# A change to a kernel

A Trainium2 kernel in raw Bass. Each change is traced through the code before it is run; then its result is given, and at the end why.

## The inputs

From the reference program:

~~~python
kernel_name = 'mk_rec_standalone_d1_rec_r8_a6d737'
_drawn_inputs = setup_inputs
def setup_inputs(seed: int=0):
    np.random.seed(seed)
    _w = jnp.asarray
    def _rec_inputs():
        import jax
        import jax.numpy as jnp
        _rk = jax.random.key(seed)
        r_x = -0.000112629 + 1.00026 * jax.random.normal(jax.random.fold_in(_rk, 1), (1024, 50, 300), jnp.float32)
        r_label_embedding = -1.64977e-06 + 0.999867 * jax.random.normal(jax.random.fold_in(_rk, 2), (1024, 200, 300), jnp.float32)
        return (r_x, r_label_embedding)
    r_x, r_label_embedding = _rec_inputs()
    def _L0_rec_setup():
        import jax, jax.numpy as jnp
        import numpy as np
        E, U, C, T, N, B, K = (300, 300, 4, 8, 50, 512, 200)
        P = E * (E - 1) // 2
        PAD = jnp.float32(-2 ** 32 + 1)
        def _attn_pool(x, mask, w_a, b_a, w_b):
            score = jnp.exp((x @ w_a + b_a) @ w_b)
            score = jnp.where(mask == 0, PAD, score)
            p = jax.nn.softmax(score, axis=1)
            return jnp.einsum('bne,bn->be', x, p[..., 0])
        key = jax.random.key(seed)
        ks = jax.random.split(key, 20)
        s = 0.02
        return {'x': jax.random.normal(ks[0], (B, N, E), jnp.float32), 'label_embedding': jax.random.normal(ks[1], (B, K, U), jnp.float32), 'w1': jax.random.normal(ks[2], (E, T), jnp.float32) * s, 'b1': jnp.zeros((T,), jnp.float32), 'w2': jax.random.normal(ks[3], (T, 1), jnp.float32) * s, 'w3': jax.random.normal(ks[4], (E, T), jnp.float32) * s, 'b3': jnp.zeros((T,), jnp.float32), 'w4': jax.random.normal(ks[5], (T, 1), jnp.float32) * s, 'w5': jax.random.normal(ks[6], (2 * E, E), jnp.float32) * s, 'b5': jnp.zeros((E,), jnp.float32), 'w6': jax.random.normal(ks[7], (E, E), jnp.float32) * s, 'b6': jnp.zeros((E,), jnp.float32), 'w7': jax.random.normal(ks[8], (P, E), jnp.float32) * s, 'b7': jnp.zeros((E,), jnp.float32), 'w8': jax.random.normal(ks[9], (2 * E, U), jnp.float32) * s, 'b8': jnp.zeros((U,), jnp.float32), 'v': jax.random.uniform(ks[10], (E, C), jnp.float32)}
    _L0_rec_all = _L0_rec_setup()
    _L0_rec_in = {k: v for k, v in _L0_rec_all.items() if k in ('w1', 'b1', 'w2', 'w3', 'b3', 'w4', 'w5', 'b5', 'w6', 'b6', 'w7', 'b7', 'w8', 'b8', 'v')}
    del _L0_rec_all
    return {'r_x': r_x, 'r_label_embedding': r_label_embedding, 'L0_rec_w1': _L0_rec_in['w1'], 'L0_rec_b1': _L0_rec_in['b1'], 'L0_rec_w2': _L0_rec_in['w2'], 'L0_rec_w3': _L0_rec_in['w3'], 'L0_rec_b3': _L0_rec_in['b3'], 'L0_rec_w4': _L0_rec_in['w4'], 'L0_rec_w5': _L0_rec_in['w5'], 'L0_rec_b5': _L0_rec_in['b5'], 'L0_rec_w6': _L0_rec_in['w6'], 'L0_rec_b6': _L0_rec_in['b6'], 'L0_rec_w7': _L0_rec_in['w7'], 'L0_rec_b7': _L0_rec_in['b7'], 'L0_rec_w8': _L0_rec_in['w8'], 'L0_rec_b8': _L0_rec_in['b8'], 'L0_rec_v': _L0_rec_in['v']}
def setup_inputs(seed=0):
    import zlib
    import numpy as np
    out = dict(_drawn_inputs(seed))
    spreads = {'L0_rec_b1': (0.0, 0.8),
     'L0_rec_b3': (0.0, 0.8),
     'L0_rec_b5': (0.0, 0.1),
     'L0_rec_b6': (0.0, 0.1),
     'L0_rec_b7': (0.0, 0.1),
     'L0_rec_b8': (0.0, 0.1)}
    factors = {'L0_rec_w1': 8.0, 'L0_rec_w2': 8.0, 'L0_rec_w3': 8.0, 'L0_rec_w4': 8.0}
    for name, (base, spread) in spreads.items():
        noise = np.random.default_rng([zlib.crc32(name.encode()), seed]).standard_normal(out[name].shape)
        drawn = base * np.exp(spread * noise) if base else spread * noise
        out[name] = jnp.asarray(drawn.astype(out[name].dtype))
    for name, factor in factors.items():
        out[name] = (out[name] * factor).astype(out[name].dtype)
    return out
~~~

## The kernel

This version passes the check below. Parts that the changes do not touch are left out, as marked.

~~~python
from contextlib import ExitStack
import concourse.bass as bass
from concourse import mybir
F32 = mybir.dt.float32
U32 = mybir.dt.uint32
BF16 = mybir.dt.bfloat16
F32R = mybir.dt.float32r
ALU = mybir.AluOpType
ACT = mybir.ActivationFunctionType
AX = mybir.AxisListType
P = 128
PAD = float(-2 ** 32 + 1)
def rec_kernel(nc, x, label, w1, b1, w2, w3, b3, w4, w5, b5, w6, b6, w7, b7, w8, b8, v, out):
    B, N, E = x.shape
    K = label.shape[1]
    HID = w1.shape[1]
    VC = v.shape[1]
    PAIRS = E * (E - 1) // 2
    NBT = B // P
    CHUNKS = [(c * P, min(P, E - c * P)) for c in range((E + P - 1) // P)]
    NCH = len(CHUNKS)
    UB = P // 2
    T = N // 2
    NS = B // UB
    XSLOTS = 3
    XPRE, XBODY, XLOOPS = 4, 6, 2
    XPOST = NS - XPRE - XBODY * XLOOPS
    MAX_AT, NORM_AT = 3, 12
    EXP_AT, OUT_AT = 3, 11
    ACT_STEPS = (13, 24)
    FOLD_AT = 13
    PE_STEPS = (3, 7)
    HALVES = ((0, (T + 1) // 2), ((T + 1) // 2, T))
    DG, AG = 4, 2
    DGS, AGS = -(-T // DG), -(-T // AG)
    assert DGS % 2 == 1 and AGS % 2 == 1 and XBODY % 6 == 0 and XPRE % 2 == 0
    KB = 13
    BLK = P * KB
    NBLK = (PAIRS + BLK - 1) // BLK
    LASTP = (PAIRS - (NBLK - 1) * BLK) // KB
    assert LASTP * KB == PAIRS - (NBLK - 1) * BLK
    TB = 3
    BODY = 2 * TB
    LOOPS = (NBLK - 1) // BODY
    REST = NBLK - BODY * LOOPS
    assert NBLK % 2 == 1 and NBLK % TB == 0 and REST % 2 == 1
    GROUPS = [(0, 3), (3, 3), (6, 2)]
    NB = max(n for _, n in GROUPS)
    WC = 4
    SPLIT = (3, 2, 1)
    PAIRS_BY = 11
    OUT8_BY = 6
    KNEXT = 10
    LR = 10
    LC = K // LR
    LSLOTS = 5
# ... lines 57 to 59 left out
    with ctx:
        def sb(name, shape, dt=F32):
            return ctx.enter_context(nc.sbuf_tensor(name, shape, dt))
        def sem(name):
            return ctx.enter_context(nc.semaphore(name))
# ... lines 65 to 67 left out
        xslot = [stream[:, 0:T * E], stream[:, T * E:2 * T * E], w7ring[:, 0:T * E]]
        xslot = [a.rearrange("p (t e) -> p t e", e=E) for a in xslot]
# ... lines 70 to 75 left out
        def take(cols, end):
            at[0] += cols
            assert at[0] <= end
            return cross[:, at[0] - cols:at[0]]
        def weights_half(h, end):
            n = HALVES[h][1] - HALVES[h][0]
            return take(n * P, end).rearrange("p (t h b) -> p t h b", t=n, h=2)
# ... lines 83 to 92 left out
        w5sb = take(2 * NCH * E, 2 * NB * BLK).rearrange("p (c e) -> p c e", e=E)
        ubc = take(2 * (E + 1), 2 * NB * BLK).rearrange("p (h e) -> p h e", h=2)
        onehot = take(UB, 2 * NB * BLK)
        cT = [sb(f"cT{k}", [P, NB * P]) for k in range(TB)]
        cHL = [sb(f"cHL{k}", [P, 2, NB * P], F32R) for k in range(TB)]
        wHL = [sb(f"wHL{k}", [P, 2, WC * E], F32R) for k in range(2)]
        score = sb("score", [P, NB, K])
# ... lines 100 to 104 left out
        w6nat, w6T = setup[:, 0:NCH * E], setup[:, NCH * E:2 * NCH * E]
        w5T = setup[:, 0:2 * NCH * E].rearrange("p (h c e) -> p h c e", h=2, c=NCH)
        w6nat, w6T = (a.rearrange("p (c e) -> p c e", e=E) for a in (w6nat, w6T))
        w8a = h_all[:, 0:NCH, :]
        w68 = h_all[:, NCH:2 * NCH, :]
        bcol = sb("bcol", [P, 2, NCH])
        gcol = sb("gcol", [P, NBLK, KB])
        ident = sb("ident", [P, P])
        ones = sb("ones", [P, P])
        brow = sb("brow", [P, E])
        B_OUT, B5, B8, B7 = range(4)
# ... lines 116 to 120 left out
        small = sb("small", [P, XSLOTS, 2, 3 * T + 8])
        w1T = flat[0:HID, 0:3, :].rearrange("p a e -> p (a e)")[:, 0:2 * (E + 1)].rearrange(
            "p (h e) -> p h e", h=2)
        vT = products[0:VC].rearrange("p a b e -> p (a b e)")[:, 0:2 * E].bitcast(F32)
        w2sb = sb("w2sb", [HID, 2])
        gflat = nc.dram_tensor("g_flat", [1, PAIRS], F32, kind="Internal").ap()
        dots = [small[:, k, :, 0:T] for k in range(XSLOTS)]
        expo = [small[:, k, :, T:2 * T] for k in range(XSLOTS)]
        prob = [small[:, k, :, 2 * T:3 * T] for k in range(XSLOTS)]
        maxi = [small[:, k, :, 3 * T:3 * T + 1] for k in range(XSLOTS)]
# ... lines 131 to 136 left out
        bank = [ctx.enter_context(nc.psum_tensor(f"bank{k}", [P, 512], F32)) for k in range(8)]
        acc = bank[0:NB]
        turned = bank[3:3 + TB]
        side = bank[6:8]
        absolutes = bank[2:6]
        small_in = sem("small_in")
        w_in = sem("w_in")
        consts = sem("consts")
        vconsts = sem("vconsts")
        set_mm = sem("set_mm")
        set_ev = sem("set_ev")
        g_stored = sem("g_stored")
        g_in = sem("g_in")
        x_in = [sem(f"x_in{k}") for k in range(XSLOTS)]
        half_used = sem("half_used")
        dots_done = sem("dots_done")
        abs_done = sem("abs_done")
        exp_done = sem("exp_done")
        max_done = sem("max_done")
        prob_raw = sem("prob_raw")
        prob_done = sem("prob_done")
        weights_done = sem("weights_done")
        pool_out = sem("pool_out")
        fold_mm = sem("fold_mm")
        fold_ev = sem("fold_ev")
# ... lines 162 to 181 left out
        STEPS = (1, 2)
        CH_BT = sum(STEPS)
        SMALL_LOADS = 3 * 2 + 2 + 2
        W_LOADS = 5 * 2 + 3 + 2 * NCH
        FOLD = 6 * NCH + 1
        def at_tile(t, m):
            return t[:, m, :] if isinstance(m, int) else t[:, bass.ds(m, 1), :].rearrange("p o e -> p (o e)")
# ... lines 189 to 194 left out
            def __init__(self, i, k):
                self.i, self.k = i, k
                self.n = i * XBODY + k
                self.slot, self.half = k % XSLOTS, k % 2
                self.m = i * (XBODY // 2) + k // 2
                self.landed = (i * (XBODY // XSLOTS) + (k // XSLOTS + 1)) * 16
                self.first = isinstance(i, int) and k == 0
                self.second = isinstance(i, int) and k == 1
            def prev(self, d):
                return Tile(self.i, self.k - d)
        def chain_under(tile):
            if tile.half:
                return [(tile.m, 0, 0)]
            return [] if tile.first else [(tile.prev(1).m, 1, step) for step in range(STEPS[1])]
        def pooling_tiles(eng):
            for k in range(XPRE):
                yield Tile(0, k)
            with eng.Fori(0, XLOOPS) as i:
                for k in range(XPRE, XPRE + XBODY):
                    yield Tile(i, k)
            for k in range(NS - XPOST, NS):
                yield Tile(0, k)
        def split_chunk(g, k):
            return k // WC if k // WC < SPLIT[g] else None
# ... lines 219 to 221 left out
        def _(sp):
            def rows_in(dst, src, s):
                full = E // P
                sp.dma_start(dst[:, 0:full, :], src[0:full * P, :].rearrange("(c p) n -> p c n", p=P)).then_inc(s, 16)
                sp.dma_start(dst[0:E - full * P, full, :], src[full * P:E, :]).then_inc(s, 16)
# ... lines 227 to 239 left out
            for k, b in ((B5, b5), (B8, b8), (B7, b7)):
                sp.dma_start(brow[32 * k:32 * k + 1, :], row(b)).then_inc(w_in, 16)
            for k, b in enumerate((b5, b6)):
                for c, (o, n) in enumerate(CHUNKS):
                    sp.dma_start(bcol[0:n, k, c:c + 1], col(b)[o:o + n, :],
                                 allow_slow_non_contiguous=True).then_inc(w_in, 16)
            for n in range(1, XSLOTS):
                sp.dma_start(xslot[n], x_v[n]).then_inc(x_in[n], 16)
            sp.wait_ge(set_ev, 5 + NCH)
            share = -(-(E - 1) // (NS - XSLOTS))
            for n in range(XSLOTS, NS):
                sp.wait_ge(half_used, 2 * (n - XSLOTS + 1))
                sp.dma_start(xslot[n % XSLOTS], x_v[n]).then_inc(x_in[n % XSLOTS], 16)
                for i in range((n - XSLOTS) * share, min((n - XSLOTS + 1) * share, E - 1)):
                    sp.dma_start(gflat[:, row_start[i]:row_start[i + 1]],
                                 gram[i % P:i % P + 1, i // P, i + 1:E]).then_inc(g_stored, 16)
            sp.wait_ge(g_stored, 16 * (E - 1))
            sp.wait_ge(consts, 1)
            full = (NBLK - 1) * BLK
            sp.dma_start(gcol[:, 0:NBLK - 1, :],
                         gflat[:, 0:full].rearrange("o (n p k) -> p (o n) k", p=P, k=KB)).then_inc(g_in, 16)
            sp.dma_start(gcol[0:LASTP, NBLK - 1, :],
                         gflat[:, full:PAIRS].rearrange("o (p k) -> (o p) k", k=KB)).then_inc(g_in, 16)
# ... lines 263 to 277 left out
            def step(ins):
                ki[0] += 1
                ins.then_inc(consts, 1)
                pool.wait_ge(consts, ki[0])
# ... lines 282 to 306 left out
        def _(pe):
            pe.wait_ge(consts, 6)
            pe.wait_ge(small_in, 16 * SMALL_LOADS)
            for hd in range(2):
                for c, (o, n) in enumerate(CHUNKS):
                    mm = pe.transpose(bank[2 + hd][0:HID, o:o + n], w1nat[0:n, hd, c, :], ident[0:n, 0:n])
                mm.then_inc(set_mm, 1)
            for c, (o, n) in enumerate(CHUNKS):
                mm = pe.transpose(bank[4][0:VC, o:o + n], vnat[0:n, c, :], ident[0:n, 0:n])
            mm.then_inc(set_mm, 1)
            pe.wait_ge(set_ev, 3)
            pe.wait_ge(vconsts, 3)
            for hd in range(2):
                pe.matmul(bank[6 + hd][:, 0:E + 1], w2bc[:, hd, :], w1T[:, hd, :],
                          start=True, stop=True).then_inc(set_mm, 1)
            for c, (o, n) in enumerate(CHUNKS):
                pe.matmul(bank[2 + c][0:n, 0:E], vT[:, o:o + n], vT, start=True, stop=True).then_inc(set_mm, 1)
            def tturn(dst, src):
                for c, (o, n) in enumerate(CHUNKS):
                    mm = pe.transpose(dst[0:n, c * P:(c + 1) * P], src[:, o:o + n], ident[:])
                return mm
            def spread_row(dst, k):
                o = 32 * k
                return pe.matmul(dst[:, 0:E], ones[o:o + 1, :], brow[o:o + 1, :], start=True, stop=False)
            def rows_mm(dst, lhs, rhs, bias, nlhs):
                mm = spread_row(dst, bias)
                for q in range(nlhs):
                    n = CHUNKS[q % NCH][1]
                    mm = pe.matmul(dst[:, 0:E], lhs(q)[0:n, :], rhs[0:n, q, :], start=False, stop=(q == nlhs - 1))
                return mm
            def chain(m, s, step):
                if step == 0:
                    pe.wait_ge(pool_out, m * 2 + s + 1)
                pe.wait_ge(chain_ev, m * CH_BT + s + step)
                dst = side[step % 2]
                if step == 0:
                    mm = tturn(dst, flat[:, s, :])
                else:
                    pools = lambda q: turnT[:, q % NCH, q // NCH, :]
                    rows_mm(dst, pools, w5sb, B5, 2 * NCH)
                    mm = rows_mm(side[0], pools, w568, B_OUT, 2 * NCH)
                mm.then_inc(chain_mm, 1)
            pe.wait_ge(w_in, 16 * W_LOADS)
            pe.wait_ge(set_ev, 5 + NCH)
            fold = bank[0:2] + bank[6:8]
            steps = iter(range(FOLD))
            def fold_step(made):
                j = next(steps)
                if max(made, j - len(fold) + 1) > 0:
                    pe.wait_ge(fold_ev, max(made, j - len(fold) + 1))
                return fold[j % len(fold)]
            for c, (o, n) in enumerate(CHUNKS):
                dst = fold_step(0)
                for q, (oq, nq) in enumerate(CHUNKS):
                    mm = pe.transpose(dst[0:n, oq:oq + nq], w6nat[0:nq, q, o:o + n], ident[0:nq, 0:nq])
                mm.then_inc(fold_mm, 1)
            for q, (oq, nq) in enumerate(CHUNKS):
                dst = fold_step(NCH)
                for c, (o, n) in enumerate(CHUNKS):
                    mm = pe.matmul(dst[0:nq, 0:E], w6T[0:n, c, oq:oq + nq], w8a[0:n, c, :],
                                   start=(c == 0), stop=(c == NCH - 1))
                mm.then_inc(fold_mm, 1)
            for hd in range(2):
                for c, (o, n) in enumerate(CHUNKS):
                    dst = fold_step(0)
                    for q, (oq, nq) in enumerate(CHUNKS):
                        mm = pe.transpose(dst[0:n, oq:oq + nq], w5sb[0:nq, hd * NCH + q, o:o + n],
                                          ident[0:nq, 0:nq])
                    mm.then_inc(fold_mm, 1)
            for hd in range(2):
                for q, (oq, nq) in enumerate(CHUNKS):
                    dst = fold_step(4 * NCH)
                    for c, (o, n) in enumerate(CHUNKS):
                        mm = pe.matmul(dst[0:nq, 0:E], w5T[0:n, hd, c, oq:oq + nq], w68[0:n, c, :],
                                       start=(c == 0), stop=(c == NCH - 1))
                    mm.then_inc(fold_mm, 1)
            dst = fold_step(2 * NCH)
            pe.matmul(dst[0:1, 0:E], ones[32 * B8:32 * B8 + 1, 0:1], brow[32 * B8:32 * B8 + 1, :],
                      start=True, stop=False)
            for k, w in ((0, w68), (1, w8a)):
                for c, (o, n) in enumerate(CHUNKS):
                    mm = pe.matmul(dst[0:1, 0:E], bcol[0:n, k, c:c + 1], w[0:n, c, :], start=False,
                                   stop=(k == 1 and c == NCH - 1))
            mm.then_inc(fold_mm, 1)
            pe.wait_ge(fold_ev, FOLD)
            for tile in pooling_tiles(pe):
                steps = chain_under(tile)
                if not tile.first and not tile.second:
                    pe.wait_ge(pool_out, tile.n - 1)
                for h, (t0, t1) in enumerate(HALVES):
                    pe.wait_ge(weights_done, tile.n * 2 + (h + 1))
                    for t in range(t0, t1):
# ... lines 399 to 401 left out
                            chain(*steps.pop(0))
                    mm.then_inc(half_used, 1)
                assert not steps
            for step in range(STEPS[1]):
                chain(NBT - 1, 1, step)
            loads = [0, 0]
            for g, (b0, nb) in enumerate(GROUPS):
                blk0, tile0 = g * NBLK, g * NBLK * KB
                def turn(blk, k):
                    if k == 0:
                        pe.wait_ge(c_ready, blk[0] + (blk0 + blk[1] + 1))
                    q = (tile0 + blk[1] * KB + k) % TB
                    for b in range(nb):
                        mm = pe.transpose(turned[q][:, b * P:(b + 1) * P],
                                          cblk[(blk0 + blk[1]) % 2][:, b, k:BLK:KB], ident[:])
                    mm.then_inc(turned_done, 1)
                def contract(blk, i, k, landed, np_):
                    slot, q = (blk0 + blk) % 2, (tile0 + blk * KB + k) % TB
                    last = blk == NBLK - 1 and k == KB - 1
# ... lines 421 to 460 left out
                def tile_step(i, blk, k, landed, np_):
                    ahead = blk * KB + k + 2
                    if not isinstance(i, int) or ahead < NBLK * KB:
                        turn((i * BODY, ahead // KB), ahead % KB)
                    contract(blk, i, k, landed, np_)
# ... lines 466 to 491 left out
        def _(act):
            def cp(dst, src):
                return nc.scalar.activation(dst, src, ACT.Copy)
            def absolute(tile, t):
                grp, r = t // AG, t % AG
                if r == 0 and not (tile.first and grp < 2):
                    act.wait_ge(abs_done, tile.n * AGS + (grp - 1))
                ins = nc.scalar.activation(absolutes[(tile.half + grp) % 2 * AG + r][:, 0:E],
                                           xslot[tile.slot][:, t, :], ACT.Abs,
                                           accum_out=absum[:, tile.slot, t:t + 1])
                if r == AG - 1 or t == T - 1:
                    ins.then_inc(abs_done, 1)
            def exps(tile):
                act.wait_ge(dots_done, (tile.n + 1) * (2 * DGS))
                for hd in range(2):
                    ins = nc.scalar.activation(expo[tile.slot][:, hd, :], dots[tile.slot][:, hd, :], ACT.Exp,
                                               bias=ubc[:, hd, E:E + 1])
                ins.then_inc(exp_done, 1)
            def softexp(tile):
                k = tile.slot
                act.wait_ge(max_done, tile.n + 1)
                for hd in range(2):
                    ins = nc.scalar.activation(prob[k][:, hd, :], expo[k][:, hd, :], ACT.Exp,
                                               bias=nmax[k][:, hd, :], accum_out=part[k][:, hd, :])
                ins.then_inc(prob_raw, 1)
            def turned_out(dst3, src):
                cp(dst3[:, 0:NCH - 1], src[:, 0:(NCH - 1) * P].rearrange("p (c b) -> p c b", b=P))
                n = CHUNKS[-1][1]
                return cp(dst3[0:n, NCH - 1], src[0:n, (NCH - 1) * P:NCH * P])
            def pools_turned(src, s):
                for c, (_, n) in enumerate(CHUNKS):
                    ins = cp(turnT[0:n, c, :, s * UB:(s + 1) * UB],
                             src[0:n, c * P:(c + 1) * P].rearrange("p (h b) -> p h b", h=2))
                return ins
            def chain_out(m, s, step):
                act.wait_ge(chain_mm, m * CH_BT + (s + step + 1))
                src = side[step % 2]
                if step == 0:
                    ins = pools_turned(src, s)
                else:
                    cp(at_tile(h_all, m), src[:, 0:E])
                    ins = cp(at_tile(out8, m), side[0][:, 0:E])
                ins.then_inc(chain_ev, 1)
            def pools_out(m, s):
                act.wait_ge(half_used, m * 4 + (2 * s + 2))
                cp(flat[:, s, :], bank[s][:, 0:E]).then_inc(pool_out, 1)
            def fold_outs():
                fold = bank[0:2] + bank[6:8]
                places = [w6T[0:n, c, :] for c, (_, n) in enumerate(CHUNKS)]
                places += [w68[0:n, c, :] for c, (_, n) in enumerate(CHUNKS)]
                places += [w5T[0:n, hd, c, :] for hd in range(2) for c, (_, n) in enumerate(CHUNKS)]
                places += [w568[0:n, hd * NCH + c, :] for hd in range(2) for c, (_, n) in enumerate(CHUNKS)]
                places += [brow[32 * B_OUT:32 * B_OUT + 1, :]]
                for j, place in enumerate(places):
                    act.wait_ge(fold_mm, j + 1)
                    cp(place, fold[j % len(fold)][0:place.shape[0], 0:E]).then_inc(fold_ev, 1)
                    yield
            full = (NBLK - 1) * BLK
            w7_v = w7[0:full, :].rearrange("(n p k) e -> n p (k e)", p=P, k=KB)
            w7_last = w7[full:PAIRS, :].rearrange("(p k) e -> p (k e)", k=KB)
            def load(slot, blk):
                act.dma_start(w7blk[slot], w7_v[blk] if isinstance(blk, int) else
                              w7_v[bass.ds(blk, 1)].rearrange("o p c -> (o p) c")).then_inc(w7_in[slot], 16)
            def load_last(slot):
                cut = LASTP // 16 * 16
                act.dma_start(w7blk[slot][0:cut], w7_last[0:cut]).then_inc(w7_in[slot], 16)
                act.dma_start(w7blk[slot][cut:LASTP], w7_last[cut:LASTP]).then_inc(w7_in[slot], 16)
            act.wait_ge(set_ev, 5 + NCH)
            fold_out = fold_outs()
            for tile in pooling_tiles(act):
                before = [] if tile.first else [tile.prev(1)]
                chains = chain_under(before[0]) if before else []
                if before:
                    exps(before[0])
                act.wait_ge(x_in[tile.slot], tile.landed)
                for t in range(T):
                    absolute(tile, t)
                    if tile.first and t >= FOLD_AT or tile.second and EXP_AT < t <= EXP_AT + FOLD - (T - FOLD_AT):
                        next(fold_out)
                    if t == EXP_AT and before:
                        softexp(before[0])
                    if t == OUT_AT and before and not before[0].first:
                        pools_out(tile.prev(2).m, tile.half)
                    if t in ACT_STEPS and chains:
                        chain_out(*chains.pop(0))
                assert not chains
            exps(Tile(0, NS - 1))
            softexp(Tile(0, NS - 1))
            pools_out(NBT - 1, 0)
            load(0, 0)
            for step in chain_under(Tile(0, NS - 1)):
                chain_out(*step)
            pools_out(NBT - 1, 1)
            for step in range(STEPS[1]):
                chain_out(NBT - 1, 1, step)
            act.wait_ge(g_in, 32)
            loads = [0, 0]
            for g, (b0, nb) in enumerate(GROUPS):
                blk0, tile0, used = g * NBLK, g * NBLK * KB, g * (NBLK - 1)
                s0, s1 = blk0 % 2, (blk0 + 1) % 2
                def scaled(tiles, blk, k, gblk, np_):
                    act.wait_ge(turned_done, tiles + (tile0 + blk * KB + k + 1))
                    q = (tile0 + blk * KB + k) % TB
                    dst = cT[q] if split_chunk(g, k) is None else cHL[q][:, 0]
                    nc.scalar.activation(dst[0:np_, 0:nb * P], turned[q][0:np_, 0:nb * P], ACT.Copy,
                                         scale=gblk[0:np_, k:k + 1]).then_inc(cT_done, 1)
                def w7_high(i, blk, chunk, landed, np_=P):
                    c = chunks0[g] + blk * SPLIT[g] + chunk
                    if chunk == 0:
                        act.wait_ge(w7_in[(blk0 + blk) % 2], landed)
                    if c > 0:
                        act.wait_ge(split_used, i * (BODY * SPLIT[g]) + c)
                    nc.scalar.activation(wHL[c % 2][0:np_, 0, :],
                                         w7blk[(blk0 + blk) % 2][0:np_, chunk * WC * E:(chunk + 1) * WC * E],
                                         ACT.Copy).then_inc(wH_done, 1)
                def w7_highs(i, blk, k, landed, np_=P, np_next=P):
                    if k % WC == 1 and k // WC + 1 < SPLIT[g]:
                        w7_high(i, blk, k // WC + 1, None, np_)
                    if k == KNEXT and landed is not None:
                        w7_high(i, blk + 1, 0, landed, np_next)
# ... lines 612 to 649 left out
        def _(dve):
            nc.vector.memset(ones[:], 1.0).then_inc(vconsts, 1)
            nc.vector.memset(padv[:], PAD).then_inc(vconsts, 1)
            dve.wait_ge(small_in, 16 * SMALL_LOADS)
            nc.vector.tensor_copy(w2bc, w2sb[:].unsqueeze(2).to_broadcast([HID, 2, P])).then_inc(vconsts, 1)
            for hd in range(2):
                dve.wait_ge(set_mm, hd + 1)
                nc.vector.tensor_copy(w1T[:, hd, 0:E], bank[2 + hd][0:HID, 0:E]).then_inc(set_ev, 1)
            dve.wait_ge(set_mm, 3)
            nc.vector.tensor_copy(vT, bank[4][0:VC, 0:E]).then_inc(set_ev, 1)
            for hd in range(2):
                dve.wait_ge(set_mm, 4 + hd)
                nc.vector.tensor_copy(ubc[:, hd, :], bank[6 + hd][:, 0:E + 1]).then_inc(set_ev, 1)
            for c, (o, n) in enumerate(CHUNKS):
                dve.wait_ge(set_mm, 6 + c)
                nc.vector.tensor_copy(gram[0:n, c, :], bank[2 + c][0:n, 0:E]).then_inc(set_ev, 1)
            dve.wait_ge(set_ev, 5 + NCH)
            SWAP = [q ^ 1 for q in range(32)]
            def score_row(tile, q):
                hd, t = q // T, q % T
                grp, r = hd * DGS + t // DG, t % DG
                if r == 0 and not (tile.first and grp < 2):
                    dve.wait_ge(dots_done, tile.n * (2 * DGS) + (grp - 1))
                ins = nc.vector.scalar_tensor_tensor(
                    out=products[:, grp % 2, r, :], in0=xslot[tile.slot][:, t, :], scalar=1.0,
                    in1=ubc[:, hd, 0:E], op0=ALU.mult, op1=ALU.mult,
                    accum_out=dots[tile.slot][:, hd, t:t + 1])
                if r == DG - 1 or t == T - 1:
                    ins.then_inc(dots_done, 1)
            LINKS = 8
            def linked(ins, n, j):
                ins.then_inc(link, 1)
                dve.wait_ge(link, n * LINKS + j)
            def carry():
                nc.vector.memset(tick[:], 0.0)
            def maxima(n, k):
                dve.wait_ge(exp_done, n + 1)
                dve.wait_ge(abs_done, (n + 1) * AGS)
                linked(nc.vector.tensor_scalar(masked[:, k, :], absum[:, k, :], 0.0, None, ALU.is_equal), n, 1)
                carry()
                for hd in range(2):
                    ins = nc.vector.copy_predicated(expo[k][:, hd, :], masked[:, k, :].bitcast(U32),
                                                    padv[:].to_broadcast([P, T]))
                linked(ins, n, 2)
                linked(nc.vector.tensor_reduce(maxi[k], expo[k], AX.X, ALU.max), n, 3)
                carry()
                linked(nc.vector.stream_shuffle(maxo[k], maxi[k], SWAP), n, 4)
                linked(nc.vector.tensor_tensor(maxi[k], maxi[k], maxo[k], ALU.max), n, 5)
                nc.vector.tensor_scalar(nmax[k], maxi[k], -1.0, None, ALU.mult).then_inc(max_done, 1)
            def normalise(n, k):
                dve.wait_ge(prob_raw, n + 1)
                carry()
                linked(nc.vector.stream_shuffle(parto[k], part[k], SWAP), n, 6)
                linked(nc.vector.tensor_tensor(total[k], part[k], parto[k], ALU.add), n, 7)
                linked(nc.vector.reciprocal(recip[k], total[k]), n, 8)
                nc.vector.tensor_tensor(prob[k], prob[k], recip[k].to_broadcast([P, 2, T]),
                                        ALU.mult).then_inc(prob_done, 1)
            for tile in pooling_tiles(dve):
                dve.wait_ge(x_in[tile.slot], tile.landed)
                for q in range(2 * T):
                    score_row(tile, q)
                    if not tile.first and q == MAX_AT:
                        maxima(tile.prev(1).n, tile.prev(1).slot)
# ... lines 713 to 716 left out
            def label_row(m, j, q):
                c, r = q // LR, q % LR
                row_in = lslot[c % LSLOTS][:, r, :]
                if r == 0:
                    dve.wait_ge(l_in[c % LSLOTS], m * (16 * LC // LSLOTS) + 16 * (c // LSLOTS + 1))
                ins = nc.vector.scalar_tensor_tensor(
                    out=row_in, in0=row_in, scalar=1.0, in1=out8[:, m, :], op0=ALU.mult, op1=ALU.mult,
                    accum_out=score[:, j, q:q + 1])
                if r == LR - 1:
                    ins.then_inc(l_used, 1)
            def rows_of(blk):
                lo, hi = blk * BLK, min((blk + 1) * BLK, PAIRS)
                return [(i, max(lo, row_start[i]), min(hi, row_start[i + 1])) for i in range(E - 1)
                        if max(lo, row_start[i]) < min(hi, row_start[i + 1])]
# ... lines 731 to 748 left out
            def w7_low(g, blk, chunk, np_):
                c = chunks0[g] + blk * SPLIT[g] + chunk
                dve.wait_ge(wH_done, c + 1)
                wb = wHL[c % 2]
                nc.vector.tensor_tensor(wb[0:np_, 1, :],
                                        w7blk[(g * NBLK + blk) % 2][0:np_, chunk * WC * E:(chunk + 1) * WC * E],
                                        wb[0:np_, 0, :].bitcast(F32), ALU.subtract).then_inc(wL_done, 1)
            def cross_low(g, blk, k, np_):
                nb = GROUPS[g][1]
                t = g * NBLK * KB + blk * KB + k
                dve.wait_ge(cT_done, t + 1)
                nc.vector.scalar_tensor_tensor(
                    out=cHL[t % TB][0:np_, 1, 0:nb * P], in0=turned[t % TB][0:np_, 0:nb * P],
                    scalar=gcol[0:np_, blk, k:k + 1], in1=cHL[t % TB][0:np_, 0, 0:nb * P].bitcast(F32),
                    op0=ALU.mult, op1=ALU.subtract).then_inc(cL_done, 1)
# ... lines 764 to 769 left out
            def load_of(g, blk):
                nb = GROUPS[g][1]
                pairs = sum(min(nb * (60 + (z - a) / 2), 60 + nb * (z - a))
                            for _, a, z in rows_of((blk + 1) % NBLK))
                if g + 1 == len(GROUPS) and blk + 1 == NBLK:
                    pairs = 0
                return SPLIT[g] * (60 + WC * E) + SPLIT[g] * WC * (120 + nb * P) + pairs
# ... lines 777 to 825 left out
_ORDER = ["r_x", "r_label_embedding"] + ["L0_rec_" + n for n in
          ("w1", "b1", "w2", "w3", "b3", "w4", "w5", "b5", "w6", "b6", "w7", "b7", "w8", "b8", "v")]
def kernel(**inputs):
# ... lines 829 to 833 left out
    for name in _ORDER:
        a = np.ascontiguousarray(inputs[name])
        arrays[f"in_{name}"] = a
        args.append(nc.dram_tensor(f"in_{name}", a.shape, mybir.dt.from_np(a.dtype), kind="ExternalInput").ap())
    users, labels = inputs["r_label_embedding"].shape[:2]
    args.append(nc.dram_tensor("scores", (users, labels), F32, kind="ExternalOutput").ap())
# ... lines 840 to 843 left out
~~~

## The check

Each version is built for the chip and then run in the instruction-level simulator with its race detector on. The run must end, and the outputs must be finite and agree with the reference within bounds. A version can fail by a data race, a semaphore race, a deadlock, NaN or inf, wrong values, a read of memory that it has not written, or a refusal by the build. The simulator fills memory that was never written with NaN and refuses most reads of bytes that still belong to an earlier tile. The race detector takes semaphore waits and drains, with what follows from them, as order. Queue order serves between TensorE's matmuls and transposes, except in the row-tile case below; on another engine it does not order a compute instruction's write after an earlier compute instruction's read, whatever the distance. It also counts as data races, when nothing orders them, two engines on one PSUM bank and 32-partition quadrant, reads included; two matmuls from different row tiles of one tiling mode into one bank and quadrant; and two Pool instructions in which different Q7 cores both read or both write the same 16 partitions, the cores being counted from each operand's start partition. A wait on an engine's compute instruction covers its earlier compute instructions. Most reads of SBUF or PSUM bytes last written under another tensor's name are refused, padding included.

## Change 1, to the kernel above

~~~diff
--- before.py
+++ after.py
@@ -26,14 +26,17 @@
     XPRE, XBODY, XLOOPS = 4, 6, 2
     XPOST = NS - XPRE - XBODY * XLOOPS
     MAX_AT, NORM_AT = 3, 12
-    EXP_AT, OUT_AT = 3, 11
-    ACT_STEPS = (13, 24)
+    EXP_AT, OUT_AT = 3, 5
+    TURN_AT, LATE_AT = 18, 4
     FOLD_AT = 13
     PE_STEPS = (3, 7)
+    TPE = 4
+    TDV = T - TPE
+    TURNED_AT = (6, 8, 10, 12)
     HALVES = ((0, (T + 1) // 2), ((T + 1) // 2, T))
-    DG, AG = 4, 2
-    DGS, AGS = -(-T // DG), -(-T // AG)
-    assert DGS % 2 == 1 and AGS % 2 == 1 and XBODY % 6 == 0 and XPRE % 2 == 0
+    DG, AG = 4, 1
+    DGS, AGS = -(-TDV // DG), -(-T // AG)
+    assert TPE % 2 == 0 and AGS % 2 == 1 and XBODY % 6 == 0 and XPRE % 2 == 0
     KB = 13
     BLK = P * KB
     NBLK = (PAIRS + BLK - 1) // BLK
@@ -93,6 +96,8 @@
         w5sb = take(2 * NCH * E, 2 * NB * BLK).rearrange("p (c e) -> p c e", e=E)
         ubc = take(2 * (E + 1), 2 * NB * BLK).rearrange("p (h e) -> p h e", h=2)
         onehot = take(UB, 2 * NB * BLK)
+        rowT = take(2 * NCH * P, 2 * NB * BLK).rearrange("p (k c) -> p k c", k=2)
+        ucol = take(2 * NCH, 2 * NB * BLK)
         cT = [sb(f"cT{k}", [P, NB * P]) for k in range(TB)]
         cHL = [sb(f"cHL{k}", [P, 2, NB * P], F32R) for k in range(TB)]
         wHL = [sb(f"wHL{k}", [P, 2, WC * E], F32R) for k in range(2)]
@@ -124,7 +129,7 @@
         vT = products[0:VC].rearrange("p a b e -> p (a b e)")[:, 0:2 * E].bitcast(F32)
         w2sb = sb("w2sb", [HID, 2])
         gflat = nc.dram_tensor("g_flat", [1, PAIRS], F32, kind="Internal").ap()
-        dots = [small[:, k, :, 0:T] for k in range(XSLOTS)]
+        dots = [small[:, k, :, 0:TDV] for k in range(XSLOTS)]
         expo = [small[:, k, :, T:2 * T] for k in range(XSLOTS)]
         prob = [small[:, k, :, 2 * T:3 * T] for k in range(XSLOTS)]
         maxi = [small[:, k, :, 3 * T:3 * T + 1] for k in range(XSLOTS)]
@@ -138,7 +143,9 @@
         acc = bank[0:NB]
         turned = bank[3:3 + TB]
         side = bank[6:8]
-        absolutes = bank[2:6]
+        absolutes = bank[2:4]
+        turning = bank[4:6]
+        SCORES = 384
         small_in = sem("small_in")
         w_in = sem("w_in")
         consts = sem("consts")
@@ -151,6 +158,9 @@
         half_used = sem("half_used")
         dots_done = sem("dots_done")
         abs_done = sem("abs_done")
+        row_turned = sem("row_turned")
+        rowT_out = sem("rowT_out")
+        row_scored = sem("row_scored")
         exp_done = sem("exp_done")
         max_done = sem("max_done")
         prob_raw = sem("prob_raw")
@@ -245,7 +255,7 @@
                                  allow_slow_non_contiguous=True).then_inc(w_in, 16)
             for n in range(1, XSLOTS):
                 sp.dma_start(xslot[n], x_v[n]).then_inc(x_in[n], 16)
-            sp.wait_ge(set_ev, 5 + NCH)
+            sp.wait_ge(set_ev, 7 + NCH)
             share = -(-(E - 1) // (NS - XSLOTS))
             for n in range(XSLOTS, NS):
                 sp.wait_ge(half_used, 2 * (n - XSLOTS + 1))
@@ -321,6 +331,11 @@
                           start=True, stop=True).then_inc(set_mm, 1)
             for c, (o, n) in enumerate(CHUNKS):
                 pe.matmul(bank[2 + c][0:n, 0:E], vT[:, o:o + n], vT, start=True, stop=True).then_inc(set_mm, 1)
+            for c, (o, n) in enumerate(CHUNKS):
+                for hd in range(2):
+                    mm = pe.matmul(bank[5][0:n, 2 * c + hd:2 * c + hd + 1], w1T[:, hd, o:o + n],
+                                   w2sb[:, hd:hd + 1], start=True, stop=True)
+            mm.then_inc(set_mm, 1)
             def tturn(dst, src):
                 for c, (o, n) in enumerate(CHUNKS):
                     mm = pe.transpose(dst[0:n, c * P:(c + 1) * P], src[:, o:o + n], ident[:])
@@ -346,53 +361,70 @@
                     rows_mm(dst, pools, w5sb, B5, 2 * NCH)
                     mm = rows_mm(side[0], pools, w568, B_OUT, 2 * NCH)
                 mm.then_inc(chain_mm, 1)
-            pe.wait_ge(w_in, 16 * W_LOADS)
-            pe.wait_ge(set_ev, 5 + NCH)
-            fold = bank[0:2] + bank[6:8]
-            steps = iter(range(FOLD))
-            def fold_step(made):
-                j = next(steps)
-                if max(made, j - len(fold) + 1) > 0:
-                    pe.wait_ge(fold_ev, max(made, j - len(fold) + 1))
-                return fold[j % len(fold)]
-            for c, (o, n) in enumerate(CHUNKS):
-                dst = fold_step(0)
-                for q, (oq, nq) in enumerate(CHUNKS):
-                    mm = pe.transpose(dst[0:n, oq:oq + nq], w6nat[0:nq, q, o:o + n], ident[0:nq, 0:nq])
-                mm.then_inc(fold_mm, 1)
-            for q, (oq, nq) in enumerate(CHUNKS):
-                dst = fold_step(NCH)
-                for c, (o, n) in enumerate(CHUNKS):
-                    mm = pe.matmul(dst[0:nq, 0:E], w6T[0:n, c, oq:oq + nq], w8a[0:n, c, :],
-                                   start=(c == 0), stop=(c == NCH - 1))
-                mm.then_inc(fold_mm, 1)
-            for hd in range(2):
+            def fold_weights():
+                pe.wait_ge(w_in, 16 * W_LOADS)
+                fold = bank[0:2] + bank[6:8]
+                steps = iter(range(FOLD))
+                def fold_step(made):
+                    j = next(steps)
+                    if max(made, j - len(fold) + 1) > 0:
+                        pe.wait_ge(fold_ev, max(made, j - len(fold) + 1))
+                    return fold[j % len(fold)]
                 for c, (o, n) in enumerate(CHUNKS):
                     dst = fold_step(0)
                     for q, (oq, nq) in enumerate(CHUNKS):
-                        mm = pe.transpose(dst[0:n, oq:oq + nq], w5sb[0:nq, hd * NCH + q, o:o + n],
-                                          ident[0:nq, 0:nq])
+                        mm = pe.transpose(dst[0:n, oq:oq + nq], w6nat[0:nq, q, o:o + n], ident[0:nq, 0:nq])
                     mm.then_inc(fold_mm, 1)
-            for hd in range(2):
                 for q, (oq, nq) in enumerate(CHUNKS):
-                    dst = fold_step(4 * NCH)
+                    dst = fold_step(NCH)
                     for c, (o, n) in enumerate(CHUNKS):
-                        mm = pe.matmul(dst[0:nq, 0:E], w5T[0:n, hd, c, oq:oq + nq], w68[0:n, c, :],
+                        mm = pe.matmul(dst[0:nq, 0:E], w6T[0:n, c, oq:oq + nq], w8a[0:n, c, :],
                                        start=(c == 0), stop=(c == NCH - 1))
                     mm.then_inc(fold_mm, 1)
-            dst = fold_step(2 * NCH)
-            pe.matmul(dst[0:1, 0:E], ones[32 * B8:32 * B8 + 1, 0:1], brow[32 * B8:32 * B8 + 1, :],
-                      start=True, stop=False)
-            for k, w in ((0, w68), (1, w8a)):
-                for c, (o, n) in enumerate(CHUNKS):
-                    mm = pe.matmul(dst[0:1, 0:E], bcol[0:n, k, c:c + 1], w[0:n, c, :], start=False,
-                                   stop=(k == 1 and c == NCH - 1))
-            mm.then_inc(fold_mm, 1)
-            pe.wait_ge(fold_ev, FOLD)
-            for tile in pooling_tiles(pe):
+                for hd in range(2):
+                    for c, (o, n) in enumerate(CHUNKS):
+                        dst = fold_step(0)
+                        for q, (oq, nq) in enumerate(CHUNKS):
+                            mm = pe.transpose(dst[0:n, oq:oq + nq], w5sb[0:nq, hd * NCH + q, o:o + n],
+                                              ident[0:nq, 0:nq])
+                        mm.then_inc(fold_mm, 1)
+                for hd in range(2):
+                    for q, (oq, nq) in enumerate(CHUNKS):
+                        dst = fold_step(4 * NCH)
+                        for c, (o, n) in enumerate(CHUNKS):
+                            mm = pe.matmul(dst[0:nq, 0:E], w5T[0:n, hd, c, oq:oq + nq], w68[0:n, c, :],
+                                           start=(c == 0), stop=(c == NCH - 1))
+                        mm.then_inc(fold_mm, 1)
+                dst = fold_step(2 * NCH)
+                pe.matmul(dst[0:1, 0:E], ones[32 * B8:32 * B8 + 1, 0:1], brow[32 * B8:32 * B8 + 1, :],
+                          start=True, stop=False)
+                for k, w in ((0, w68), (1, w8a)):
+                    for c, (o, n) in enumerate(CHUNKS):
+                        mm = pe.matmul(dst[0:1, 0:E], bcol[0:n, k, c:c + 1], w[0:n, c, :], start=False,
+                                       stop=(k == 1 and c == NCH - 1))
+                mm.then_inc(fold_mm, 1)
+                pe.wait_ge(fold_ev, FOLD)
+            def score_rows(tile):
+                n = tile.n * TPE
+                pe.wait_ge(x_in[tile.slot], tile.landed)
+                for r in range(TPE + 1):
+                    if r < TPE:
+                        if not (tile.first and r < 2):
+                            pe.wait_ge(rowT_out, n + (r - 1))
+                        mm = tturn(turning[r % 2], xslot[tile.slot][:, TDV + r, :])
+                        mm.then_inc(row_turned, 1)
+                    if r == 1 and not (tile.first or tile.second):
+                        pe.wait_ge(pool_out, tile.n - 1)
+                    if r:
+                        pe.wait_ge(rowT_out, n + r)
+                        o = SCORES + 2 * (r - 1)
+                        for c, (_, w) in enumerate(CHUNKS):
+                            mm = pe.matmul(bank[tile.half][:, o:o + 2],
+                                           rowT[0:w, (r - 1) % 2, c * P:(c + 1) * P],
+                                           ucol[0:w, 2 * c:2 * c + 2], start=(c == 0), stop=(c == NCH - 1))
+                        mm.then_inc(row_scored, 1)
+            def pool_rows(tile):
                 steps = chain_under(tile)
-                if not tile.first and not tile.second:
-                    pe.wait_ge(pool_out, tile.n - 1)
                 for h, (t0, t1) in enumerate(HALVES):
                     pe.wait_ge(weights_done, tile.n * 2 + (h + 1))
                     for t in range(t0, t1):
@@ -402,6 +434,14 @@
                             chain(*steps.pop(0))
                     mm.then_inc(half_used, 1)
                 assert not steps
+            pe.wait_ge(set_ev, 7 + NCH)
+            for tile in pooling_tiles(pe):
+                score_rows(tile)
+                if tile.first:
+                    fold_weights()
+                else:
+                    pool_rows(tile.prev(1))
+            pool_rows(Tile(0, NS - 1))
             for step in range(STEPS[1]):
                 chain(NBT - 1, 1, step)
             loads = [0, 0]
@@ -501,10 +541,23 @@
                                            accum_out=absum[:, tile.slot, t:t + 1])
                 if r == AG - 1 or t == T - 1:
                     ins.then_inc(abs_done, 1)
+            def turned_row(tile, r):
+                n = tile.n * TPE
+                act.wait_ge(row_turned, n + (r + 1))
+                if not (tile.first and r < 2):
+                    act.wait_ge(row_scored, n + (r - 1))
+                full, w = (NCH - 1) * P, CHUNKS[-1][1]
+                cp(rowT[:, r % 2, 0:full], turning[r % 2][:, 0:full])
+                cp(rowT[0:w, r % 2, full:], turning[r % 2][0:w, full:NCH * P]).then_inc(rowT_out, 1)
             def exps(tile):
+                act.wait_ge(row_scored, (tile.n + 1) * TPE)
+                of_pe = bank[tile.half][:, SCORES:SCORES + 2 * TPE].rearrange("p (t h) -> p h t", h=2)
+                for hd in range(2):
+                    nc.scalar.activation(expo[tile.slot][:, hd, TDV:T], of_pe[:, hd], ACT.Exp,
+                                         bias=ubc[:, hd, E:E + 1])
                 act.wait_ge(dots_done, (tile.n + 1) * (2 * DGS))
                 for hd in range(2):
-                    ins = nc.scalar.activation(expo[tile.slot][:, hd, :], dots[tile.slot][:, hd, :], ACT.Exp,
+                    ins = nc.scalar.activation(expo[tile.slot][:, hd, 0:TDV], dots[tile.slot][:, hd, :], ACT.Exp,
                                                bias=ubc[:, hd, E:E + 1])
                 ins.then_inc(exp_done, 1)
             def softexp(tile):
@@ -556,11 +609,12 @@
                 cut = LASTP // 16 * 16
                 act.dma_start(w7blk[slot][0:cut], w7_last[0:cut]).then_inc(w7_in[slot], 16)
                 act.dma_start(w7blk[slot][cut:LASTP], w7_last[cut:LASTP]).then_inc(w7_in[slot], 16)
-            act.wait_ge(set_ev, 5 + NCH)
+            act.wait_ge(set_ev, 7 + NCH)
             fold_out = fold_outs()
             for tile in pooling_tiles(act):
                 before = [] if tile.first else [tile.prev(1)]
                 chains = chain_under(before[0]) if before else []
+                late = chain_under(tile.prev(2))[1:] if before and not before[0].first else []
                 if before:
                     exps(before[0])
                 act.wait_ge(x_in[tile.slot], tile.landed)
@@ -570,13 +624,17 @@
                         next(fold_out)
                     if t == EXP_AT and before:
                         softexp(before[0])
+                    if t == LATE_AT and late:
+                        chain_out(*late[0])
+                    if t in TURNED_AT:
+                        turned_row(tile, TURNED_AT.index(t))
                     if t == OUT_AT and before and not before[0].first:
                         pools_out(tile.prev(2).m, tile.half)
-                    if t in ACT_STEPS and chains:
-                        chain_out(*chains.pop(0))
-                assert not chains
+                    if t == TURN_AT and chains:
+                        chain_out(*chains[0])
             exps(Tile(0, NS - 1))
             softexp(Tile(0, NS - 1))
+            chain_out(NBT - 2, 1, 1)
             pools_out(NBT - 1, 0)
             load(0, 0)
             for step in chain_under(Tile(0, NS - 1)):
@@ -663,10 +721,14 @@
             for c, (o, n) in enumerate(CHUNKS):
                 dve.wait_ge(set_mm, 6 + c)
                 nc.vector.tensor_copy(gram[0:n, c, :], bank[2 + c][0:n, 0:E]).then_inc(set_ev, 1)
-            dve.wait_ge(set_ev, 5 + NCH)
+            dve.wait_ge(set_mm, 6 + NCH)
+            full, n = 2 * (NCH - 1), CHUNKS[-1][1]
+            nc.vector.tensor_copy(ucol[:, 0:full], bank[5][:, 0:full]).then_inc(set_ev, 1)
+            nc.vector.tensor_copy(ucol[0:n, full:], bank[5][0:n, full:2 * NCH]).then_inc(set_ev, 1)
+            dve.wait_ge(set_ev, 7 + NCH)
             SWAP = [q ^ 1 for q in range(32)]
             def score_row(tile, q):
-                hd, t = q // T, q % T
+                hd, t = q // TDV, q % TDV
                 grp, r = hd * DGS + t // DG, t % DG
                 if r == 0 and not (tile.first and grp < 2):
                     dve.wait_ge(dots_done, tile.n * (2 * DGS) + (grp - 1))
@@ -674,7 +736,7 @@
                     out=products[:, grp % 2, r, :], in0=xslot[tile.slot][:, t, :], scalar=1.0,
                     in1=ubc[:, hd, 0:E], op0=ALU.mult, op1=ALU.mult,
                     accum_out=dots[tile.slot][:, hd, t:t + 1])
-                if r == DG - 1 or t == T - 1:
+                if r == DG - 1 or t == TDV - 1:
                     ins.then_inc(dots_done, 1)
             LINKS = 8
             def linked(ins, n, j):
@@ -706,7 +768,7 @@
                                         ALU.mult).then_inc(prob_done, 1)
             for tile in pooling_tiles(dve):
                 dve.wait_ge(x_in[tile.slot], tile.landed)
-                for q in range(2 * T):
+                for q in range(2 * TDV):
                     score_row(tile, q)
                     if not tile.first and q == MAX_AT:
                         maxima(tile.prev(1).n, tile.prev(1).slot)
~~~

### Trace

1. The diff, in order.
 - Constants: `TPE = 4` and `TDV = 21`; `DGS = 6`; `AG = 1`, so `AGS = 25`; `TURNED_AT = (6, 8, 10, 12)`; `OUT_AT = 5`, `TURN_AT = 18`, `LATE_AT = 4`.
 - `rowT` (768 columns) and `ucol` (6) are taken from `cross`; `dots` narrows to 21 columns.
 - `absolutes` becomes banks 2 and 3, `turning` banks 4 and 5; scores go to columns 384:392 of bank 0 or 1. New semaphores: `row_turned`, `rowT_out`, `row_scored`.
 - The waits on `set_ev` rise to `7 + NCH` = 10; six small matmuls go to bank 5, with one more `set_mm`.
 - PE: the fold moves into `fold_weights()`, after `score_rows` of tile 0; pooling lags one tile.
 - ACT: `turned_row`, a split `exps`, a late chain step.
 - DVE: copies to `ucol`, and `score_row` over 21 rows.

2. Setup counts. `set_mm` receives 2 + 1 + 2 + 3 + 1 = 9, and DVE waits for `6 + NCH` = 9. `set_ev` receives 2 + 1 + 2 + 3 + 2 = 10. Both agree. Bank 5 gets one column per `2 * c + hd`, each with `start=True`. By the Trainium skill's PSUM page, that flag clears bits and not data, so the earlier columns survive. For the last chunk only 44 partitions are written, and DVE reads `bank[5][0:n, full:2 * NCH]` with n = 44. `w1T` is ordered by `pe.wait_ge(set_ev, 3)`, and `w2sb` by `small_in`. This closes.

3. Does an even `DGS` break the products ring? A tile has 12 groups, so `grp % 2` keeps alternating across tiles. Group g waits for `tile.n * 12 + (grp - 1)`, which covers group g-2. The last group of a head holds t = 20 only and increments at `t == TDV - 1`. The ring closes.

4. Absolutes with `AG = 1`. The global index is 25n + t; the bank is `(tile.half + grp) % 2`, which has the same parity. The wait for 25n + grp - 1 covers the use two back. `maxima` waits for `(n + 1) * AGS`. Closed.

5. Is `rowT` fully written? ACT writes `[:, 0:256]` and `[0:44, 256:384]`; PE reads 128, 128 and 44 partitions. In tile 0, r = 2, PE waits for `rowT_out` 1 before overwriting bank 4, and ACT waits for `row_scored` 1 before overwriting `rowT` slot 0. In a middle tile n = 7, r = 0: PE waits for 27, which covers row 26 and so also row 26's bank 4. `TPE` is even, so parity holds. Closed. The space in `cross` cannot be formed, since some of the `take` calls are left out.

6. Do scores collide with pooling in steady state? Tile n writes `bank[tile.half]` after `pe.wait_ge(pool_out, tile.n - 1)`, placed at r = 1 before the first score matmul. For n = 15 that is 14, so tile 13 has been copied out of bank 1. Pooling of tile n waits for `weights_done`, which comes from the softmax and hence follows `exps`. The steady state closes; the fold banks remain.

7. Who else uses bank 0 between the scores of tile 0 and their read? `fold_weights()` runs on PE straight after `score_rows(Tile 0)`, with `fold = bank[0:2] + bank[6:8]`. Step j uses `fold[j % 4]`, so bank 0 belongs to j = 0, 4, 8, 12 and 16. ACT reads the tile 0 scores in `exps(before[0])` at the start of tile 1: `of_pe = bank[tile.half][:, SCORES:SCORES + 2 * TPE]`, which is bank 0 on all 128 partitions.

8. Run ACT by hand. In tile 0, `tile.first and t >= FOLD_AT` fires for t = 13 to 24, twelve times, so outputs j = 0 to 11 leave and `fold_ev` reaches 12 at t = 24. ACT then enters tile 1 and calls `exps`, whose only wait ahead of the bank 0 reads is `row_scored` 4, long met. PE at j = 12 calls `fold_step(4 * NCH)`, whose wait is max(12, 9) = 12. It opens on that same increment, and PE writes `dst[0:nq, 0:E]` with nq = 128 into bank 0.

9. Is there an order in either direction? ACT does not wait for `fold_mm` 13 before `exps`; that wait comes at t = 4 of tile 1. PE waits on no increment issued after `exps`; `fold_ev` 12 precedes it. So a PE write and an ACT read of bank 0, all four quadrants, are unordered. Disjoint columns (0:300 against 384:392) do not help: the Trainium skill's PSUM page says that two engines on one bank and quadrant collide whatever the addresses, and the check counts that as a data race. Both sides are released by the same point of ACT's stream, so they also fall close together in time. In the old code `exps` read only SBUF `dots`, so it had no such pair.

10. Can tile 1 proceed after that? The remaining fold outputs fall at `EXP_AT < t <= 3 + 19 - 12`, that is t = 4 to 10. At t = 6 outputs j = 12, 13 and 14 have gone, so `fold_ev` is 15. Then `turned_row(tile, 0)` waits for `row_turned` 4 + 1 = 5. Only `score_rows(Tile 1)` can give the fifth, after `fold_weights()`, whose last line is `pe.wait_ge(fold_ev, FOLD)` with FOLD = 19. ACT would supply 16 to 19 only at t = 7 to 10. The two engines wait on each other for ever. This is a second, certain fault, and it comes later in the run than step 8.

11. Remaining places. `chain_out` for the late step at t = 4 needs tile n-2, which first exists at n = 2; with `chain_under(...)[1:]` and the extra `chain_out(NBT - 2, 1, 1)` at the end, the step order is kept. The `pool_rows` loop and its chain placement are partly left out, and the verdict does not rest on them. `late` and `chains` leave no fault that the printed lines show.

12. Weighing. Two faults are certain from printed lines. The deadlock stands at t = 6 of ACT's tile 1. The bank 0 conflict between fold step 12 and `exps(Tile 0)` comes before it, at the very start of tile 1, and no semaphore orders it. The forecast is that the race detector reports the bank conflict first; a hang is the alternative if that conflict goes unreported.

Verdict before the run: it fails with a data race (chance of passing: 2 in 100).

### Result

The version failed with a data race.

~~~text
PsumBankConflict: PSUM bank conflict (core 0): PE WRITE(bank0) and the earlier Activation READ(bank0) both use PSUM bank 0, partitions 0-31, and nothing orders them: the earlier instruction is Activation instruction #47 and engine PE is only synchronized with Activation instructions through #45.
Prior Instruction I-6686 : ACT Activation out=[dt.float32@small_set+129:[[498, 128], [1, 4]]] in=[dt.float32@bank0_set+385:[[512, 128], [2, 4]], dt.float32@cross_set+8929:[[9984, 128], [1, 1]], 1, 0] func=ActivationFunctionType.Exp 
Current Instruction I-855 :  PE Matmult wait:S[fold_ev]>=12 out=[dt.float32@bank0_set:[[512, 128], [1, 300]]] in=[dt.float32@h_all_set+900:[[2400, 128], [1, 300]], dt.float32@out8_set:[[2400, 128], [1, 128]]] start_tensor_calc=True stop_tensor_calc=False tile_size=(128, 128) tile_position=(0, 0) 
~~~

## Trying a fix

Steps 7 to 9 found it: I-855, waiting for `fold_ev` 12, is fold output 12 in bank 0, and I-6686 is tile 0's second-head read in `exps`. The repair must put all 19 fold outputs before `exps`; that also removes step 10's deadlock.

~~~diff
--- before.py
+++ after.py
@@ -621,5 +621,5 @@
                 for t in range(T):
                     absolute(tile, t)
-                    if tile.first and t >= FOLD_AT or tile.second and EXP_AT < t <= EXP_AT + FOLD - (T - FOLD_AT):
+                    if tile.first and t >= FOLD_AT:
                         next(fold_out)
                     if t == EXP_AT and before:
@@ -633,4 +633,7 @@
                     if t == TURN_AT and chains:
                         chain_out(*chains[0])
+                if tile.first:
+                    for _ in fold_out:
+                        pass
             exps(Tile(0, NS - 1))
             softexp(Tile(0, NS - 1))
~~~

ACT takes 12 outputs at t = 13 to 24 and the other seven before tile 1, so its wait for `fold_mm` 19 orders every fold write before `exps`. PE needs only `fold_ev` meanwhile, then passes `FOLD` and turns tile 1's rows. The score columns survive the fold, which writes at most 0:300. The printed counts of the lagged pooling and late chain close; the left-out Pool waits and buffer reuse are the remaining risk. Chance of passing: 84 in 100.

The patched version passed the check.

The pass confirms that the patched version has neither the bank conflict nor the deadlock; it was not run on a chip. The patch cures both, giving up the overlap of seven fold outputs with tile 1's `absolute` calls. "Must put all 19" is too strong: bank 0 is last used at step 16. "PE needs only `fold_ev`" omits `pe.wait_ge(w_in, 16 * W_LOADS)`.

## Why change 1 failed

The rule, from the message, the stated check and the Trainium skill's PSUM page, is that two engines on one bank and quadrant conflict when nothing orders them, whatever the columns. Before the change, `exps` read no PSUM, so a fold step running beside it had nothing to meet there.

A chip can be harmed too: the PSUM page measures a hardware error and wrong read data when the accesses overlap.

The trace in hindsight. The forecast was right about the result and its order. Steps 7 to 9 decided it. Two wordings in step 9 are too wide. "PE waits on no increment issued after `exps`" holds for step 12, but fold step 16 waits for `fold_ev` 13 and the last line for 19, both issued later. "`exps` read only SBUF `dots`" omits the bias `ubc`, also SBUF. Neither alters the finding.

Step 10's deadlock recounts correctly. The failing run did not show it; the patched version lacks it, since it drains `fold_out` at the end of tile 0, before tile 1's first `turned_row`. Step 6's `weights_done` chain and step 11's chain placement rest on left-out lines. The `cross` space doubt is settled by the build.

To carry over. When a setup phase is moved after the first loop stage and results now wait in PSUM, list the banks the setup reuses and check that a semaphore orders each reuse against every read of those results. Then check that both engines interleave setup and loop work in compatible order.
